# A change to a kernel

A Trainium2 kernel in raw Bass. Each change is traced through the code before it is run; then its result is given, and at the end why.

## The inputs

The reference program's inputs, by name, type and shape:

~~~text
L0_attn_x: float32 [2, 1024, 128]
L0_attn_Wq: float32 [128, 128]
L0_attn_bq: float32 [128]
L0_attn_Wk: float32 [128, 128]
L0_attn_bk: float32 [128]
L0_attn_Wv: float32 [128, 128]
L0_attn_bv: float32 [128]
L0_ffn_router_w: float32 [8, 128]
L0_ffn_w1: float32 [8, 128, 512]
L0_ffn_b1: float32 [8, 512]
L0_ffn_w2: float32 [8, 512, 128]
L0_ffn_b2: float32 [8, 128]
L0_c: float32 [2, 128]
L0_wmod: float32 [128, 768]
L1_attn_Wq: float32 [128, 1024]
L1_attn_Wk: float32 [128, 1024]
L1_attn_Wv: float32 [128, 1024]
L1_attn_Wo: float32 [1024, 128]
L1_attn_rel_emb: float32 [32, 16]
L1_ffn_wi: float32 [512, 128]
L1_ffn_bi: float32 [512]
L1_ffn_wo: float32 [128, 512]
L1_ffn_bo: float32 [128]
L1_ffn_lora_A: float32 [8, 16, 128]
L1_ffn_lora_B: float32 [8, 512, 16]
L1_ffn_gate_w: float32 [8, 128]
L1_ffn_gate_b: float32 [8]
L1_c: float32 [2, 128]
L1_wmod: float32 [128, 768]
~~~

## The kernel

This version passes the check below. Parts that the changes do not touch are left out, as marked.

~~~python
from contextlib import ExitStack
import numpy as np
import concourse.bass as bass
from concourse import mybir
F32 = mybir.dt.float32
F32R = mybir.dt.float32r
BF16 = mybir.dt.bfloat16
U32 = mybir.dt.uint32
ALU = mybir.AluOpType
ACT = mybir.ActivationFunctionType
AX = mybir.AxisListType
P = 128
B, S, D = 2, 1024, 128
TB = S // P
NT = B * TB
E = 8
F = 512
FC = F // P
N = B * S
CAP = -(-3 * N // (2 * E))
CT = CAP // P
H, DK = 16, 64
PAIRS = H // 2
R = 16
BUCKETS = 32
EPS = 1e-5
QK_SCALE = float(D) ** -0.5
NEG = -3.0e38
# ... lines 29 to 36 stand in the diff
    for col in range(VEC - 1):
        rel = col - (S - 1)
        n = abs(rel)
# ... lines 40 to 45 left out
def build(nc, rel_hot, L0_attn_x, L0_attn_Wq, L0_attn_bq, L0_attn_Wk, L0_attn_bk, L0_attn_Wv, L0_attn_bv,
# ... lines 47 to 50 left out
    with ExitStack() as ctx:
        ctx.enter_context(nc.allow_non_contiguous_dma(reason="small weight rearrangements"))
        def sb(name, shape, dt=F32):
            return ctx.enter_context(nc.sbuf_tensor(name, shape, dt))
        def ps(name, cols):
# ... lines 56 to 71 stand in the diff
        modc = sb("modc", [P, 2, 4, B])
        bst = sb("bst", [P, NT, 6])
# ... lines 74 to 95 stand in the diff
        w2 = part(arena, 4096, E * F).rearrange("p (e c d) -> p e c d", e=E, c=FC)
        slotT = part(arena, 8192, E * CAP)
        slot_rows = part(arena, 11264, E * CAP).rearrange("p (t d) -> p t d", t=E * CT)
        wmod = [part(arena, 14336, 768), part(arena, 15104, 768)]
        siluT = part(arena, 15872, 4)
        before = part(arena, 15876, 64).bitcast(BF16)
# ... lines 102 to 107 left out
        flat = strips[:, :, :, :].rearrange("p a h n -> p (a h n)")
# ... lines 109 to 111 left out
        w0T = part(flat, 3 * N + 384, 384).rearrange("p (w d) -> p w d", w=3)
        bvb = part(flat, 3 * N + 768, D)
        raw = part(flat, 0, 13 * P).rearrange("p (w d) -> p w d", w=13)
# ... lines 115 to 127 stand in the diff
        tmp = probsT[:, :, :, :, :].rearrange("p a h k q -> p (a h k) q")
        tmp1, tmp2 = tmp[:, 0:NT, :], tmp[:, NT:2 * NT, :]
        gates = mod[:, :, :, 0:4:3, :].rearrange("p l b m d -> p (l b) m d")
# ... lines 131 to 137 stand in the diff
        rows = V1[0:ROWS, 1, 0, :]
        vec_sb = arena[0:H, 8192:8192 + VEC]
        hot_sb = arena[32:32 + BUCKETS, 8192:8192 + VEC]
        rel_sb = arena[32:32 + BUCKETS, 8192 + VEC:8192 + VEC + H]
        zero_rows = part(arena, 11264, E * CAP)
        SC = [ps("SC0", 2 * 512), ps("SC1", 2 * 512)]
        PT = [ps("PTA", 512), ps("PTB", 512)]
        CX = ps("CX", 512)
        MI = ps("MI", 512)
        CX0 = [CX[:, 0:P], MI[:, 0:P]]
        four = [PT[0][:, :], PT[1][:, :], CX[:, :], MI[:, :]]
        four_sc = [SC[0][:, 0:512], SC[0][:, 512:1024], SC[1][:, 0:512], SC[1][:, 512:1024]]
        sems = {}
        def ev(name):
            if name not in sems:
                sems[name] = ctx.enter_context(nc.semaphore("s_" + name))
            return sems[name]
# ... lines 155 to 158 left out
        def bc_tiles(ap, n):
            return ap.unsqueeze(1).to_broadcast([ap.shape[0], n, ap.shape[1]])
        def tiles(b):
            return slice(b * TB, (b + 1) * TB)
        fills0 = [(kind, b, half) for b in range(B) for kind in "qkv" for half in range(2)]
# ... lines 164 to 322 stand in the diff
                    ins = pe.matmul(bank[:, t * P:(t + 1) * P], hT[:, at + t * P:at + (t + 1) * P], wpair[:, 2, :],
                                    start=True, stop=True)
            else:
                for n, (hp, wp) in enumerate(((0, 0), (1, 0), (0, 1))):
                    rhs = h_parts[hp][:, at:at + CK]
                    if kind == "q":
# ... lines 329 to 397 stand in the diff
            sp.dma_start(rows[C_B1:C_B1 + 32, :], L0_ffn_b1.rearrange("e (c f) -> (e c) f", c=FC)).then_inc(ev("ld_rows"), 16)
            sp.dma_start(rows[C_BQ:C_BQ + 1, :], L0_attn_bq.unsqueeze(0)).then_inc(ev("ld_rows"), 16)
            sp.dma_start(rows[C_BK:C_BK + 1, :], L0_attn_bk.unsqueeze(0)).then_inc(ev("ld_rows"), 16)
# ... lines 401 to 416 left out
            sp.dma_start(b2b, L0_ffn_b2.unsqueeze(0).to_broadcast([P, E, D])).then_inc(ev("ld_b2"), 16)
            sp.wait_ge(ev("zeros"), 1)
            sp.dma_start(slots_in[0:E * CAP, :].rearrange("(p r) d -> p (r d)", p=P), zero_rows).then_inc(ev("slots_zeroed"), 16)
            sp.wait_ge(ev("vec_ready"), 4)
# ... lines 421 to 430 stand in the diff
                sp.dma_start(slot_rows[:, at:at + E * CT // 2, :],
                             slots_in[at * P:(at + E * CT // 2) * P, :].rearrange("(t p) d -> p t d", p=P)).then_inc(ev("slots_loaded%d" % half), 16)
            for e in range(E):
# ... lines 434 to 452 stand in the diff
            for c in range(FC):
                sp.dma_start(raw[:, LB + c, :].rearrange("f (e r) -> f e r", e=E),
                             L1_ffn_lora_B[:, c * P:(c + 1) * P, :].rearrange("e f r -> f e r")).then_inc(ev("ld_ffn"), 16)
            sp.dma_start(bob, L1_ffn_bo.unsqueeze(0).to_broadcast([P, D])).then_inc(ev("ld_ffn"), 16)
            sp.dma_start(gbb, L1_ffn_gate_b.unsqueeze(0).to_broadcast([P, E])).then_inc(ev("ld_ffn"), 16)
# ... lines 458 to 465 left out
        def _(pool):
            steps = [0]
            def link(ins):
                steps[0] += 1
                ins.then_inc(ev("pool_step"), 1)
                pool.wait_ge(ev("pool_step"), steps[0])
# ... lines 472 to 484 left out
            pool.iota(iota_n, [[P, NT]], base=E * CAP, channel_multiplier=1,
                      allow_small_or_imprecise_dtypes=True).then_inc(ev("consts"), 1)
# ... lines 487 to 492 stand in the diff
                link(pool.tensor_tensor(tmp2[:, tiles(b), :], tmp2[:, tiles(b), :], bc_tiles(mod[:, 0, b, 1, :], TB), ALU.add))
            pool.wait_ge(ev("slots_zeroed"), 16)
            pool.wait_ge(ev("slot_numbers"), 1)
            for t in range(NT):
                pool.indirect_dma_start(slots_in, bass.IndirectOffsetOnAxis(ap=slot_s[:, t:t + 1], axis=0),
                                        tmp2[:, t, :], None).then_inc(ev("scattered"), 16)
            pool.wait_ge(ev("ld_pair"), 48)
            pool.tensor_copy(wsplit[:, 0, :, :], wpair[:, 0:2, :]).then_inc(ev("w_high"), 1)
            pool.wait_ge(ev("w_high"), 1)
            pool.tensor_tensor(wsplit[:, 1, :, :], wpair[:, 0:2, :], wsplit[:, 0, :, :].bitcast(F32),
                               ALU.subtract).then_inc(ev("w_split"), 1)
            pool.wait_ge(ev("slots_stored"), 16 * E)
            for t in range(NT):
                pool.indirect_dma_start(tmp1[:, t, :], None, slots_out,
                                        bass.IndirectOffsetOnAxis(ap=slot_g[:, t:t + 1], axis=0)).then_inc(ev("gathered%d" % (t // 4)), 16)
            for k in range(4):
# ... lines 509 to 524 stand in the diff
                pool.tensor_tensor(w_parts[:, w, 1, :], full, w_parts[:, w, 0, :].bitcast(F32),
                                   ALU.subtract).then_inc(ev("ffn_w_split"), 1)
            for k in range(4):
                pool.wait_ge(ev("hT_ready"), 12 + k + 1)
                at = slice(k * 512, (k + 1) * 512)
                link(pool.tensor_copy(h_ffn[0][:, at], hT[:, at]))
                pool.tensor_tensor(h_ffn[1][:, at], hT[:, at], h_ffn[0][:, at].bitcast(F32),
                                   ALU.subtract).then_inc(ev("ffn_h_split"), 1)
        @block.scalar
        def _(act):
# ... lines 535 to 544 left out
            def norm_out(n, batches=(0, 1)):
# ... lines 546 to 548 left out
                for k in [2 * b + half for b in batches for half in range(2)]:
                    act.wait_ge(ev("h_turned"), 4 * n + k + 1)
                    act.activation(hT[:, k * 512:(k + 1) * 512], four_sc[k], ACT.Identity,
                                   scale=modc[:, layer, m + 1, k // 2:k // 2 + 1],
# ... lines 553 to 559 stand in the diff
                act.wait_ge(ev("mod_full"), k + 1)
                act.copy(mod[:, k // 2, k % 2, :, :].rearrange("p m d -> p (m d)"), four_sc[k]).then_inc(ev("mod_copied"), 1)
            norm_out(0)
            for k in range(4):
                act.wait_ge(ev("vec_full"), k + 1)
                act.mul(vec_sb[:, k * 512:(k + 1) * 512], four[k][0:H, :], -1.0).then_inc(ev("vec_ready"), 1)
            act.wait_ge(ev("gates_ready"), 1)
            n_qk = 0
            for f, (kind, b, half) in enumerate(fills0):
# ... lines 569 to 572 left out
                act.activation(dst[:, b * S + half * 512:b * S + half * 512 + 512], four[f % 4], ACT.Identity,
                               bias=cols[:, col:col + 1]).then_inc(ev("qk0_out"), 1)
                n_qk += 1
            for i in range(NT + 2):
                if i < NT:
# ... lines 578 to 581 left out
                    act.activation(probs[:, i % 2, 0:w], SC[i % 2][:, 0:w], ACT.Exp, bias=nmax[:, i % 4:i % 4 + 1],
                                   scale=QK_SCALE, accum_out=rsum[:, i % 8:i % 8 + 1]).then_inc(ev("exp0"), 1)
# ... lines 584 to 599 left out
            for e in range(E):
                for c in range(FC):
# ... lines 602 to 604 left out
                    act.activation(gelu[:, e % 2, c, 0:CAP], four_sc[c][:, 0:CAP], ACT.Gelu,
                                   bias=cols[:, e * FC + c:e * FC + c + 1]).then_inc(ev("gelu_out"), 1)
            norm_roots(2, (0,))
            norm_out(2, (0,))
            for c in range(6):
                act_chunk(act, 0, c)
# ... lines 611 to 626 stand in the diff
            act.wait_ge(ev("logits_shifted"), 2)
            act.activation(rt[:, 1, :, :], rt[:, 0, :, :], ACT.Exp).then_inc(ev("router_exp"), 1)
            for k in range(4):
                act.wait_ge(ev("low_full"), k + 1)
                if k >= 1:
                    act.wait_ge(ev("masked"), 2 * k)
                act.copy(lowrank[0], MI[:, :]).then_inc(ev("low_ready"), 1)
                for j in range(2):
                    for c in range(FC):
# ... lines 636 to 639 left out
                        act.activation(act_r[:, j, c, :], four_sc[n % 4], ACT.Relu,
                                       bias=cols[:, C_BI + c:C_BI + c + 1]).then_inc(ev("relu_out"), 1)
        @block.vector
        def _(dve):
            steps = [0]
            def link(ins):
                steps[0] += 1
                ins.then_inc(ev("dve_step"), 1)
                dve.wait_ge(ev("dve_step"), steps[0])
            tt, ts, red = dve.tensor_tensor, dve.tensor_scalar, dve.tensor_reduce
# ... lines 650 to 652 left out
            tt(siluT, siluT, cols[:, C_C:C_C + 4], ALU.mult).then_inc(ev("silu_ready"), 1)
            def norm_variance(n, b):
# ... lines 655 to 657 left out
                ts(st[:, 2, tiles(b)], mv[:, tiles(b), 1], EPS, None, ALU.add).then_inc(ev("var_ready"), 1)
            def norm_stats(n, batches=(0, 1)):
# ... lines 660 to 665 stand in the diff
                    norm_variance(n, b)
            def norm_rows(n, batches=(0, 1)):
                for b in batches:
                    dve.wait_ge(ev("var_ready"), 2 * n + b + 1)
                    dve.wait_ge(ev("root_ready"), 2 * n + b + 1)
                    root, var = st[:, 3, tiles(b)], st[:, 2, tiles(b)]
                    link(dve.reciprocal(st[:, 4, tiles(b)], root))
                    link(tt(st[:, 4, tiles(b)], st[:, 4, tiles(b)], var, ALU.mult))
                    link(tt(st[:, 4, tiles(b)], st[:, 4, tiles(b)], root, ALU.add))
                    link(ts(st[:, 4, tiles(b)], st[:, 4, tiles(b)], 0.5, None, ALU.mult))
                    link(dve.reciprocal(st[:, 5, tiles(b)], st[:, 4, tiles(b)]))
                    for t in range(b * TB, b * TB + TB):
                        ins = ts(h[:, t, :], x[:, t, :], mv[:, t, 0:1], st[:, 5, t:t + 1], ALU.subtract, ALU.mult)
                        if t % 4 == 3:
                            ins.then_inc(ev("h_ready"), 1)
# ... lines 681 to 696 left out
            for f, (kind, b, half) in enumerate(fills0):
# ... lines 698 to 700 left out
                t0 = b * TB + 4 * half
# ... lines 702 to 796 left out
            for c in range(3):
                dve_chunk(dve, 0, c)
# ... lines 799 to 820 stand in the diff
                                          op0=ALU.mult, op1=ALU.add))
            first_max(st[:, 5, :], rt[:, 3, :, :])
            link(tt(rt[:, 3, :, :], rt[:, 3, :, :], rt[:, 2, :, :], ALU.subtract))
            ts(st[:, 4, :], st[:, 5, :], 1.0, None, ALU.mult).then_inc(ev("hot2_ready"), 1)
# ... lines 825 to 861 left out
        def _(pe):
            mm = pe.matmul
# ... lines 864 to 882 left out
            for layer in range(2):
                for n, m in enumerate((0, 1, 3, 4)):
                    at = 64 + layer * 8 + n * 2
# ... lines 886 to 904 left out
            for f, (kind, b, half) in enumerate(fills0):
# ... lines 906 to 909 left out
                at = b * S + half * 512
# ... lines 911 to 1016 left out
            pe.wait_ge(ev("h_split"), 2)
            for c in range(6):
# ... lines 1019 to 1048 stand in the diff
                for c in range(FC):
                    if k >= 1:
                        pe.wait_ge(ev("relu_out"), 8 * k - 3 + c)
# ... lines 1052 to 1113 left out
~~~

## The check

Each version is built for the chip and then run in the instruction-level simulator with its race detector on. The run must end, and the outputs must be finite and agree with the reference within bounds. A version can fail by a data race, a semaphore race, a deadlock, NaN or inf, wrong values, a read of memory that it has not written, or a refusal by the build. The simulator fills memory that was never written with NaN and refuses most reads of bytes that still belong to an earlier tile.

## Change 1, to the kernel above

~~~diff
--- before.py
+++ after.py
@@ -29,8 +29,11 @@
 VEC = 2048
 STRIP = S + (TB - 1) * P
 CK = 512
-STEPS = 4 * TB
-UNIT = 2 * TB
+UNITS = PAIRS * B
+TILES = UNITS * TB
+GROUPS = TILES // 2
+FILLS = TILES // 4
+RING = 3
 ROWS = 64
 def rel_one_hot():
     hot = np.zeros((BUCKETS, VEC), np.float32)
@@ -56,16 +59,17 @@
             return ctx.enter_context(nc.psum_tensor(name, [P, cols], F32))
         slots_in = nc.dram_tensor("slots_in", (E * CAP + N, D), F32, kind="Internal").ap()
         slots_out = nc.dram_tensor("slots_out", (E * CAP, D), F32, kind="Internal").ap()
-        x_saved = nc.dram_tensor("x_saved", (N, D), F32, kind="Internal").ap().rearrange("(t p) d -> p t d", p=P)
         bias_vec = nc.dram_tensor("bias_vec", (H, VEC), F32, kind="Internal")
-        with nc.sbuf_tensor("x", [P, NT, D], F32) as x:
-            pass
+        x = sb("x", [P, NT, D])
         h_high = sb("h_high", [P, N], F32R)
-        with nc.sbuf_tensor("arena", [P, PAIRS * N], F32) as arena:
-            pass
-        sb("arena_head", [P, (PAIRS - 1) * N])
         h_low = sb("h_low", [P, N], F32R)
         h_parts = (h_high, h_low)
+        with nc.sbuf_tensor("arena", [P, 8 * N], F32) as arena:
+            pass
+        soft = sb("soft", [P, RING, 2, S])
+        PTs = sb("PTs", [P, 2, 2, TB, 2 * P])
+        ctxs = sb("ctxs", [P, 4, 2 * P])
+        w_parts = sb("w_parts", [P, 2, 2, CK], F32R)
         hT = sb("hT", [P, N])
         ident = sb("ident", [P, P])
         mod = sb("mod", [P, 2, B, 4, D])
@@ -74,22 +78,23 @@
         mv = sb("mv", [P, NT, 2])
         cols = sb("cols", [P, ROWS])
         probs = sb("probs", [P, 2, S])
-        probsT = sb("probsT", [P, 2, 2, TB, P])
-        QS = sb("QS", [P, 2, 2, S], F32R)
-        KS = sb("KS", [P, 2, 2, 2, S], F32R)
-        stage = sb("stage", [P, 4, CK], F32R)
+        qk0 = sb("qk0", [P, 4, S], F32R)
+        with nc.sbuf_tensor("probsT", [P, 2, 2, TB, P], F32) as probsT:
+            pass
+        qk1 = sb("qk1", [P, 4, S], F32R)
+        qk = (qk0, qk1)
         V1 = sb("V1", [P, 2, TB, P])
         wpair = sb("wpair", [P, 3, P])
         wsplit = sb("wsplit", [P, 2, 2, P], F32R)
         strips = sb("strips", [P, 2, 2, STRIP])
-        Rsb = sb("Rsb", [P, 2, P])
-        nmax = sb("nmax", [P, 4])
+        Rsb = sb("Rsb", [P, 1, P])
+        nmax = sb("nmax", [P, 2 * RING])
         rsum = sb("rsum", [P, 8])
-        rinv = sb("rinv", [P, 4])
-        rwide = sb("rwide", [P, 2, 2, DK])
+        rinv = sb("rinv", [P, 2 * RING])
+        woall = sb("woall", [P, PAIRS, D])
+        wog = sb("wog", [P, B, PAIRS, D])
         st = sb("st", [P, 8, NT])
         iota8 = st[:, 1, 0:E]
-        ctxT = arena[:, :].rearrange("p (a n) -> p a n", a=PAIRS)
         def part(region, at, n):
             return region[:, at:at + n]
         w1 = part(arena, 0, E * F).rearrange("p (e f) -> p e f", e=E)
@@ -115,13 +120,9 @@
         wT = part(flat, 13 * P, 13 * P).rearrange("p (w d) -> p w d", w=13)
         bob = part(flat, 26 * P, D)
         gbb = part(flat, 27 * P, E)
-        woall = part(flat, 28 * P, PAIRS * D).rearrange("p (a d) -> p a d", a=PAIRS)
-        w_parts = stage[:, :, :].rearrange("p (w a) n -> p w a n", w=2)
-        q_flat = QS[:, :, :, :].rearrange("p b h n -> p (b h n)")
-        k_flat = KS[:, :, :, :, :].rearrange("p b h a n -> p (b h a n)")
-        h_ffn = [part(q_flat, 0, N), part(q_flat, N, N)]
-        lowrank = [part(k_flat, 0, 512), part(k_flat, 512, 512)]
-        masked = part(k_flat, 1024, 2048).rearrange("p (j a n) -> p j a n", j=2, a=2)
+        h_ffn = [qk0[:, 0:2, :].rearrange("p a n -> p (a n)"), qk0[:, 2:4, :].rearrange("p a n -> p (a n)")]
+        lowrank = [part(h_high, 0, 512), part(h_high, 512, 512)]
+        masked = h_low[:, :].rearrange("p (j a n) -> p j a n", j=2, a=2)
         passes = ((0, 0), (1, 0), (0, 1))
         hot_wide = part(flat, 0, 8 * P).rearrange("p (j t d) -> p j t d", j=2, t=4)
         h = probs[:, :, :].rearrange("p a (t d) -> p (a t) d", d=D)
@@ -131,7 +132,6 @@
         g_up, g_down, g_pos = [tmp[:, 8 * k:8 * k + 8, :].rearrange("p (a m) d -> p a m d", m=2) for k in range(3)]
         gelu = tmp[:, 0:24, :].rearrange("p (a c t) q -> p a c (t q)", a=2, c=FC)
         act_r = tmp.rearrange("p (a c t) q -> p a c (t q)", a=2, c=FC)
-        stage1 = tmp2.rearrange("p (w t) d -> p w (t d)", w=4).bitcast(F32R)
         b2b = V1[:, 0, :, :]
         rt = V1[:, 1, 1:7, :].rearrange("p a (t e) -> p a t e", e=E)
         causal = V1[:, 1, 7, :]
@@ -164,159 +164,69 @@
         def out_of(f):
             mine = [g for g in range(f + 1) if (fills0[g][0] == "v") == (fills0[f][0] == "v")]
             return ("v0_out" if fills0[f][0] == "v" else "qk0_out"), len(mine)
-        def load_strips(sp, copy, p):
-            sp.dma_start(strips[:, copy, :, :],
-                         bass.AP(bias_vec, p * (2 * VEC), [[1, P], [VEC, 2], [1, STRIP]])).then_inc(ev("strips%d" % copy), 16)
+        def load_strips(sp, p):
+            sp.dma_start(strips[:, p % 2, :, :],
+                         bass.AP(bias_vec, p * (2 * VEC), [[1, P], [VEC, 2], [1, STRIP]])).then_inc(ev("strips%d" % (p % 2)), 16)
         def load_weights(sp, p):
             for n, w in enumerate((L1_attn_Wq, L1_attn_Wk, L1_attn_Wv)):
                 sp.dma_start(wpair[:, n, :], w[:, bass.ts(p, P)]).then_inc(ev("ld_pair"), 16)
-        def stack_half(sp, u, half):
-            b, n = (u % 2, u) if isinstance(u, int) else (u[1], 2 * u[0] + u[1])
-            first = isinstance(u, int)
-            for k in ((1, 0) if first and half == 1 else (0, 1)):
-                sp.wait_ge(ev("low_out"), 4 * n + 2 * half + k + 1)
-                at = slice(half * 512, half * 512 + 512)
-                for hd in range(2):
-                    mine = slice(hd * DK, hd * DK + DK)
-                    for side in range(2):
-                        rows_ = slice(side * DK, side * DK + DK)
-                        if k == 0:
-                            sp.dma_start(QS[rows_, b, hd, at].bitcast(F32),
-                                         stage_of(u, half)[mine, side, :].bitcast(F32)).then_inc(
-                                             ev("first_q%d" % half if first else "stacked_q"), 16)
-                        else:
-                            sp.dma_start(KS[rows_, b, hd, :, at].bitcast(F32),
-                                         stage_of(u, half)[mine, 2:4, :].bitcast(F32)).then_inc(ev("stacked_k"), 16)
-        def pair_dma(sp, p, last=False):
-            sp.wait_ge(ev("scores"), STEPS * p)
-            for half in range(2):
-                stack_half(sp, (p, 1), half)
-            if last:
+        chunks = [("q", 0), ("k", 0), ("q", 1), ("k", 1), ("v", 0), ("v", 1)]
+        def middle(n):
+            u, i = n // TB, n % TB
+            if n < 0:
+                return "none", 0, 0
+            if n >= TILES:
+                return ("wo", FILLS - 1, 0) if n == TILES + 2 else ("none", 0, 0)
+            if u == UNITS - 1:
+                return {0: ("turn", 0, 0), 1: ("turn", 1, 0), 2: ("wo", FILLS - 3, 0), 3: ("turn", 2, 0), 4: ("turn", 3, 0),
+                        7: ("wo", FILLS - 2, 0)}.get(i, ("none", 0, 0))
+            if i < 6:
+                return "chunk", u + 1, i
+            if i == 6:
+                return ("wo", 2 * u - 1, 0) if u else ("none", 0, 0)
+            return "wo", 2 * u, 0
+        def chunk_bank(u, c):
+            return four[c % 4] if u == 0 else MI[:, :]
+        def act_chunk(act, u, c):
+            kind, q = chunks[c]
+            act.wait_ge(ev("proj_full"), 6 * u + c + 1)
+            if kind == "v":
+                if u >= 2:
+                    act.wait_ge(ev("pv_done"), 4 * (u - 1))
+                act.copy(V1[:, u % 2, 4 * q:4 * q + 4, :].rearrange("p t d -> p (t d)"), chunk_bank(u, c)).then_inc(ev("high_out"), 1)
                 return
-            sp.wait_ge(ev("proj_full"), 12 * p + 12)
-            load_weights(sp, p + 1)
-            sp.wait_ge(ev("nmax_done"), STEPS * p + UNIT)
-            load_strips(sp, 0, p + 1)
-            for half in range(2):
-                stack_half(sp, (p + 1, 0), half)
-            sp.wait_ge(ev("nmax_done"), STEPS * p + STEPS)
-            load_strips(sp, 1, p + 1)
-        chunks = [("q", 0), ("k", 0), ("q", 1), ("k", 1), ("v", 0), ("v", 1)]
-        def chunk_bank(u, c):
-            return four[c % 4] if isinstance(u, int) else MI[:, :]
-        def stage_of(u, q):
-            return stage1 if isinstance(u, int) and q == 1 else stage[:, :, :]
-        def has_chunk(i, last):
-            return i < STEPS and i % 2 == 0 and i % UNIT < 12 and not (last and i >= UNIT)
-        def act_chunk(act, u, c):
-            b, n = (u % 2, u) if isinstance(u, int) else (u[1], 2 * u[0] + u[1])
-            kind, q = chunks[c]
-            act.wait_ge(ev("proj_full"), 6 * n + c + 1)
-            if kind == "v":
-                act.copy(V1[:, b, 4 * q:4 * q + 4, :].rearrange("p t d -> p (t d)"), chunk_bank(u, c)).then_inc(ev("high_out"), 1)
-                return
-            k = 0 if kind == "q" else 2
-            if not isinstance(u, int):
-                if kind == "k":
-                    act.wait_ge(ev("stacked_k"), 64 * (2 * n + q))
-                elif isinstance(n, int) and n == 1 and q == 0:
-                    act.wait_ge(ev("first_q0"), 64)
-                else:
-                    act.wait_ge(ev("stacked_q"), 64 * (2 * n + q) - 128)
-            act.mul(stage_of(u, q)[:, k, :], chunk_bank(u, c), -1.0 if kind == "q" else 1.0).then_inc(ev("high_out"), 1)
-        def act_step(act, p, i, first=False, last=False):
-            n = STEPS * p + i
-            G = STEPS // 2
-            if i % 2 == 0 and not (first and i < 4) and i < STEPS + 4:
-                g = i // 2 - 2
-                act.wait_ge(ev("r_full"), G * p + g + 1)
-                if not (first and g < 2):
-                    act.wait_ge(ev("ctx_out"), G * p + g - 1)
-                act.copy(Rsb[:, g % 2, :], MI[:, 0:P]).then_inc(ev("r_out"), 1)
-            if not (first and i < 2) and i < STEPS + 2:
-                j = (i - 2) % STEPS
-                act.wait_ge(ev("ptA_full"), n - 1)
-                if first and i == 4:
-                    act.wait_ge(ev("first_q1"), 64)
-                if not (first and i < 6):
-                    act.wait_ge(ev("pv_done"), G * p + (i - 2) // 2 - 1)
-                act.copy(probsT[:, (j // 2) % 2, j % 2, 0:4, :].rearrange("p k q -> p (k q)"),
-                         PT[0][:, :]).then_inc(ev("ptA_out"), 1)
-            if i < STEPS:
-                act.wait_ge(ev("nmax_done"), n + 1)
-                if not (first and i < 2):
-                    act.wait_ge(ev("ptB_full"), n - 1)
-                act.activation(probs[:, i % 2, :], SC[i % 2][:, :], ACT.Exp, bias=nmax[:, i % 4:i % 4 + 1],
-                               scale=-1.0, accum_out=rsum[:, i % 4:i % 4 + 1]).then_inc(ev("exp_done"), 1)
-            if has_chunk(i, last):
-                act_chunk(act, (p + i // UNIT, (i // UNIT + 1) % 2), i % UNIT // 2)
-        def pair_act(act, p, first=False, last=False):
-            for i in range(STEPS):
-                act_step(act, p, i, first, last)
+            if u >= 2:
+                act.wait_ge(ev("scores"), 2 * TB * (u - 1))
+            act.mul(qk[u % 2][:, 0 if kind == "q" else 2, q * CK:(q + 1) * CK], chunk_bank(u, c),
+                    -1.0 if kind == "q" else 1.0).then_inc(ev("high_out"), 1)
         def dve_chunk(dve, u, c):
-            n = u if isinstance(u, int) else 2 * u[0] + u[1]
             kind, q = chunks[c]
             if kind == "v":
                 return
             k = 0 if kind == "q" else 2
-            dve.wait_ge(ev("high_out"), 6 * n + c + 1)
-            dve.scalar_tensor_tensor(out=stage_of(u, q)[:, k + 1, :], in0=chunk_bank(u, c), scalar=-1.0 if kind == "q" else 1.0,
-                                     in1=stage_of(u, q)[:, k, :].bitcast(F32), op0=ALU.mult, op1=ALU.subtract).then_inc(ev("low_out"), 1)
-        def dve_step(dve, p, i, first=False, last=False):
-            n = STEPS * p + i
-            if i % 2 == 0 and not (first and i < 6):
-                g = i // 2 - 3
-                dve.wait_ge(ev("r_out"), STEPS // 2 * p + g + 1)
-                dve.wait_ge(ev("pv_done"), STEPS // 2 * p + g + 1)
-                gg = g % (STEPS // 2)
-                pair = p if g >= 0 else p - 1
-                dve.tensor_tensor(arena[:, bass.ds(pair * N + gg * P, P)],
-                                  bass.AP(CX, P - 1, [[512, P], [-1, P]]),
-                                  bass.AP(Rsb, (g % 2) * P + P - 1, [[2 * P, P], [-1, P]]), ALU.mult).then_inc(ev("ctx_out"), 1)
-            if i < STEPS:
-                b, qt, hd = i // UNIT, (i % UNIT) // 2, i % 2
-                dve.wait_ge(ev("scores"), n + 1)
-                if i % UNIT == 0:
-                    dve.wait_ge(ev("strips%d" % b), 16 * (p + 1) if isinstance(p, int) else p * 16 + 16)
-                at = (TB - 1 - qt) * P
-                dve.sem_inc(ev("minimum_started"), 1)
-                dve.tensor_tensor_reduce(SC[hd][:, :], SC[hd][:, :], strips[:, b, hd, at:at + S], 1.0, 3.4e38,
-                                         ALU.add, ALU.min, nmax[:, i % 4:i % 4 + 1]).then_inc(ev("nmax_done"), 1)
-            if not (first and i < 2) and i < STEPS + 2:
-                j = (i - 2) % STEPS
-                dve.wait_ge(ev("ptB_full"), n - 1)
-                if first and i == 4:
-                    dve.wait_ge(ev("first_q1"), 64)
-                if not (first and i < 6):
-                    dve.wait_ge(ev("pv_done"), STEPS // 2 * p + (i - 2) // 2 - 1)
-                dve.tensor_copy(probsT[:, (j // 2) % 2, j % 2, 4:8, :].rearrange("p k q -> p (k q)"),
-                                PT[1][:, :]).then_inc(ev("ptB_out"), 1)
-            if has_chunk(i, last):
-                dve_chunk(dve, (p + i // UNIT, (i // UNIT + 1) % 2), i % UNIT // 2)
-            if i % 2 == 0 and not (first and i < 2) and i < STEPS + 2:
-                j = (i - 2) % 4
-                dve.wait_ge(ev("exp_done"), n)
-                if not (first and i < 6):
-                    dve.wait_ge(ev("r_full"), STEPS // 2 * p + i // 2 - 2)
-                dve.reciprocal(rinv[:, j:j + 2], rsum[:, j:j + 2]).then_inc(ev("rinv_small"), 1)
-                dve.wait_ge(ev("rinv_small"), STEPS // 2 * p + i // 2)
-                dve.tensor_copy(rwide[:, j // 2, :, :], rinv[:, j:j + 2].unsqueeze(2).to_broadcast([P, 2, DK])).then_inc(ev("rinv_done"), 1)
-        def pair_dve(dve, p, first=False, last=False):
-            for i in range(STEPS):
-                dve_step(dve, p, i, first, last)
+            dve.wait_ge(ev("high_out"), 6 * u + c + 1)
+            dve.scalar_tensor_tensor(out=qk[u % 2][:, k + 1, q * CK:(q + 1) * CK], in0=chunk_bank(u, c),
+                                     scalar=-1.0 if kind == "q" else 1.0,
+                                     in1=qk[u % 2][:, k, q * CK:(q + 1) * CK].bitcast(F32),
+                                     op0=ALU.mult, op1=ALU.subtract).then_inc(ev("low_out"), 1)
         def pe_chunk(pe, u, c):
-            b, n = (u % 2, u) if isinstance(u, int) else (u[1], 2 * u[0] + u[1])
             kind, q = chunks[c]
+            b = u % B
             if c == 0 and b == 0:
-                pe.wait_ge(ev("w_split"), (u[0] if not isinstance(u, int) else 0) + 1)
+                pe.wait_ge(ev("w_split"), u // B + 1)
             bank = chunk_bank(u, c)
-            if isinstance(u, int):
+            if u == 0:
                 if c >= 4:
                     pe.wait_ge(ev("low_out"), c - 3)
-            elif c >= 1 and chunks[c - 1][0] != "v":
-                pe.wait_ge(ev("low_out"), 4 * n + c)
+            elif c == 0:
+                pe.wait_ge(ev("low_out"), 4 * u)
+                pe.wait_ge(ev("high_out"), 6 * u)
+                if u >= 2:
+                    pe.wait_ge(ev("x_added"), 2 * (u - 2) + 1)
+            elif chunks[c - 1][0] != "v":
+                pe.wait_ge(ev("low_out"), 4 * u + c)
             else:
-                pe.wait_ge(ev("high_out"), 6 * n + c)
+                pe.wait_ge(ev("high_out"), 6 * u + c)
             at = b * S + q * CK
             if kind == "v":
                 for t in range(4):
@@ -329,69 +239,154 @@
                         rhs = bass.AP(h_parts[hp], at + P - 1, [[N, P], [P, CK // P], [-1, P]])
                     ins = pe.matmul(bank, wsplit[:, wp, "qk".index(kind), :], rhs, start=(n == 0), stop=(n == 2))
             ins.then_inc(ev("proj_full"), 1)
-        def pe_step(pe, p, i, first=False, last=False):
-            n = STEPS * p + i
-            G = STEPS // 2
-            if i < STEPS:
-                b, qt, hd = i // UNIT, (i % UNIT) // 2, i % 2
-                if first and i in (0, TB):
-                    pe.wait_ge(ev("first_q%d" % (i // TB)), 64)
-                elif i % UNIT == 0:
-                    pe.wait_ge(ev("stacked_q"), p * 256 + 128 * b)
-                if i % UNIT == 0:
-                    pe.wait_ge(ev("stacked_k"), p * 256 + 128 * (b + 1))
-                if not (first and i < 2):
-                    pe.wait_ge(ev("exp_done"), n - 1)
-                lhs = QS[:, b, hd, qt * P:(qt + 1) * P]
-                for k in range(2):
-                    for part_ in range(2):
-                        ins = pe.matmul(SC[hd][:, k * 512:(k + 1) * 512], lhs, KS[:, b, hd, part_, k * 512:(k + 1) * 512],
-                                        start=(part_ == 0), stop=(part_ == 1))
-                ins.then_inc(ev("scores"), 1)
-            if not (first and i < 2) and i < STEPS + 2:
-                j = (i - 2) % STEPS
-                pe.wait_ge(ev("exp_done"), n - 1)
-                for half in range(2):
-                    if not (first and i < 3):
-                        pe.wait_ge(ev("ptA_out" if half == 0 else "ptB_out"), n - 2)
-                    for t in range(4):
-                        ins = pe.transpose(PT[half][:, t * P:(t + 1) * P],
-                                           probs[:, j % 2, (4 * half + t) * P:(4 * half + t + 1) * P], ident[:, :])
-                    ins.then_inc(ev("ptA_full" if half == 0 else "ptB_full"), 1)
-            if has_chunk(i, last):
-                if not (first and i < 4):
-                    pe.wait_ge(ev("r_out"), G * p + i // 2 - 1)
-                pe_chunk(pe, (p + i // UNIT, (i // UNIT + 1) % 2), i % UNIT // 2)
-            if not (first and i < 4):
-                g, half = i // 2 - 2, i % 2
-                gg = g % G
-                vb = gg // TB
-                pe.wait_ge(ev("ptA_out" if half == 0 else "ptB_out"), STEPS * p + 2 * g + 2)
-                if half == 0 and not (first and g < 1):
-                    pe.wait_ge(ev("ctx_out"), G * p + g)
+        def pe_scores(pe, n):
+            u, i = n // TB, n % TB
+            if i == 0:
+                pe.wait_ge(ev("low_out"), 4 * u + 4)
+            if n == 0:
+                pe.wait_ge(ev("hT_ready"), 12)
+            else:
+                pe.wait_ge(ev("nmax_done"), 2 * n)
+            for k in range(2):
+                for m, (qp, kp) in enumerate(((0, 2), (0, 3), (1, 2))):
+                    for hd in range(2):
+                        mine = slice(hd * DK, hd * DK + DK)
+                        ins = pe.matmul(SC[hd][:, k * CK:(k + 1) * CK], qk[u % 2][mine, qp, i * P:(i + 1) * P],
+                                        qk[u % 2][mine, kp, k * CK:(k + 1) * CK], start=(m == 0), stop=(m == 2))
+                        if k == 1 and m == 2:
+                            ins.then_inc(ev("scores"), 1)
+        def pe_turn(pe, n, hd):
+            m = 2 * n + hd
+            if m == 0:
+                pe.wait_ge(ev("high_out"), 6)
+            pe.wait_ge(ev("scaled"), m + 1)
+            for half in range(2):
+                pe.wait_ge(ev("ptA_out" if half == 0 else "ptB_out"), m)
                 for t in range(4 * half, 4 * half + 4):
-                    for hd in range(2):
-                        ins = pe.matmul(CX[hd * DK:(hd + 1) * DK, 0:P],
-                                        V1[:, vb, t, hd * DK:(hd + 1) * DK], probsT[:, gg % 2, hd, t, :],
-                                        start=(t == 0), stop=(t == TB - 1))
-                if half == 1:
-                    ins.then_inc(ev("pv_done"), 1)
-            if i % 2 == 1 and not (first and i < 3) and i < STEPS + 3:
-                g = (i - 3) // 2
-                pe.wait_ge(ev("rinv_done"), G * p + g + 1)
-                if has_chunk((i - 1) % STEPS if i < STEPS else STEPS, last):
-                    c, n6 = (i % UNIT) // 2, 2 * p + i // UNIT + 1
-                    if c < 4:
-                        pe.wait_ge(ev("low_out"), 4 * n6 + c + 1)
-                    else:
-                        pe.wait_ge(ev("high_out"), 6 * n6 + c + 1)
-                if not (first and g < 1):
-                    pe.wait_ge(ev("r_out"), G * p + g)
-                pe.transpose(MI[:, 0:P], rwide[:, g % 2, :, :].rearrange("p h d -> p (h d)"),
-                             ident[:, :]).then_inc(ev("r_full"), 1)
-        def pair_pe(pe, p, first=False, last=False):
-            for i in range(STEPS):
-                pe_step(pe, p, i, first, last)
+                    ins = pe.transpose(PT[half][:, (t % 4) * P:(t % 4 + 1) * P], soft[:, n % RING, hd, t * P:(t + 1) * P],
+                                       ident[:, :])
+                ins.then_inc(ev("ptA_full" if half == 0 else "ptB_full"), 1)
+        def pe_values(pe, g, half):
+            pe.wait_ge(ev("ptA_out" if half == 0 else "ptB_out"), 4 * g + 4)
+            if half == 0:
+                pe.wait_ge(ev("ctx_out"), g)
+            vb = g // 4 % 2
+            for t in range(4 * half, 4 * half + 4):
+                for hd in range(2):
+                    ins = pe.matmul(CX[hd * DK:(hd + 1) * DK, 0:2 * P], V1[:, vb, t, hd * DK:(hd + 1) * DK],
+                                    PTs[:, g % 2, hd, t, :], start=(t == 0), stop=(t == TB - 1))
+            if half == 1:
+                ins.then_inc(ev("pv_done"), 1)
+        def pe_wo(pe, k):
+            u = k // 2
+            pe.wait_ge(ev("ctx_out"), 2 * k + 2)
+            pe.wait_ge(ev("x_added"), k)
+            pe.wait_ge(ev("high_out"), 6 * min(u + 2, UNITS))
+            if k >= FILLS - 2:
+                pe.wait_ge(ev("wT_ready"), 4)
+            for t in range(4):
+                ins = pe.matmul(MI[:, t * P:(t + 1) * P], ctxs[:, (2 * k + t // 2) % 4, (t % 2) * P:(t % 2 + 1) * P],
+                                wog[:, u % B, u // B, :], start=True, stop=True)
+            ins.then_inc(ev("wo_full"), 1)
+        def pe_weights(pe, j):
+            if j == 0:
+                pe.wait_ge(ev("ld_ffn"), 16 * 9)
+                pe.wait_ge(ev("x_added"), FILLS - 3)
+            else:
+                pe.wait_ge(ev("wT_ready"), j)
+            if j == 2:
+                pe.wait_ge(ev("x_added"), FILLS - 2)
+            for w in range(4 * j, min(4 * j + 4, 13)):
+                ins = pe.transpose(MI[:, (w % 4) * P:(w % 4 + 1) * P], raw[:, w, :], ident[:, :])
+            ins.then_inc(ev("ffn_turned"), 1)
+        def pe_slot(pe, n):
+            if n + 2 < TILES:
+                pe_scores(pe, n + 2)
+            if 0 <= n < TILES:
+                pe_turn(pe, n, 0)
+            what, a, c = middle(n)
+            if what == "chunk":
+                pe_chunk(pe, a, c)
+            elif what == "wo":
+                pe_wo(pe, a)
+            elif what == "turn":
+                pe_weights(pe, a)
+            if 0 <= n < TILES:
+                pe_turn(pe, n, 1)
+            if 2 <= n < TILES + 2:
+                pe_values(pe, (n - 2) // 2, n % 2)
+        def act_turned(act, n, hd):
+            act.wait_ge(ev("ptA_full"), 2 * n + hd + 1)
+            if n >= 4:
+                act.wait_ge(ev("pv_done"), n // 2 - 1)
+            act.copy(PTs[:, n // 2 % 2, hd, 0:4, (n % 2) * P:(n % 2 + 1) * P],
+                     PT[0][:, :].rearrange("p (t q) -> p t q", t=4)).then_inc(ev("ptA_out"), 1)
+        def act_exp(act, n, hd):
+            j = 2 * (n % RING) + hd
+            act.wait_ge(ev("nmax_done"), 2 * n + hd + 1)
+            act.activation(soft[:, n % RING, hd, :], soft[:, n % RING, hd, :], ACT.Exp, bias=nmax[:, j:j + 1],
+                           scale=-1.0, accum_out=rsum[:, j:j + 1]).then_inc(ev("exp_done"), 1)
+        def act_slot(act, n):
+            if n >= 4 and n % 2 == 0:
+                g = (n - 4) // 2
+                act.wait_ge(ev("pv_done"), g + 1)
+                if g >= 4:
+                    act.wait_ge(ev("wo_full"), (g - 4) // 2 + 1)
+                act.copy(ctxs[:, g % 4, :].rearrange("p (t q) -> p t q", t=2),
+                         bass.AP(CX, P - 1, [[512, P], [P, 2], [-1, P]])).then_inc(ev("ctx_out"), 1)
+            if 0 <= n < TILES:
+                act_turned(act, n, 0)
+            what, a, c = middle(n)
+            if what == "chunk":
+                act_chunk(act, a, c)
+            elif what == "turn":
+                act.wait_ge(ev("ffn_turned"), a + 1)
+                w = min(4, 13 - 4 * a)
+                act.copy(wT[:, 4 * a:4 * a + w, :].rearrange("p w d -> p (w d)"), MI[:, 0:w * P]).then_inc(ev("wT_ready"), 1)
+            if 0 <= n < TILES:
+                act_turned(act, n, 1)
+            if n + 2 < TILES:
+                act_exp(act, n + 2, 0)
+                act_exp(act, n + 2, 1)
+        def dve_biased(dve, n, hd):
+            u, i = n // TB, n % TB
+            m, j = 2 * n + hd, 2 * (n % RING) + hd
+            dve.wait_ge(ev("scores"), m + 1)
+            if n % (B * TB) == 0:
+                dve.wait_ge(ev("strips%d" % (u // B % 2)), 16 * (u // B // 2 + 1))
+            if n >= RING:
+                dve.wait_ge(ev("ptB_full"), m - 2 * RING + 1)
+            at = (TB - 1 - i) * P
+            dve.tensor_tensor_reduce(soft[:, n % RING, hd, :], SC[hd][:, :], strips[:, u // B % 2, hd, at:at + S], 1.0, 3.4e38,
+                                     ALU.add, ALU.min, nmax[:, j:j + 1]).then_inc(ev("nmax_done"), 1)
+        def dve_turned(dve, n, hd):
+            dve.wait_ge(ev("ptB_full"), 2 * n + hd + 1)
+            if n >= 4:
+                dve.wait_ge(ev("pv_done"), n // 2 - 1)
+            dve.tensor_copy(PTs[:, n // 2 % 2, hd, 4:8, (n % 2) * P:(n % 2 + 1) * P],
+                            PT[1][:, :].rearrange("p (t q) -> p t q", t=4)).then_inc(ev("ptB_out"), 1)
+        def dve_slot(dve, n):
+            if 0 <= n + 1 < TILES:
+                j = 2 * ((n + 1) % RING)
+                dve.wait_ge(ev("exp_done"), 2 * (n + 2))
+                dve.reciprocal(rinv[:, j:j + 2], rsum[:, j:j + 2]).then_inc(ev("rinv_done"), 1)
+            if n + 2 < TILES:
+                dve_biased(dve, n + 2, 0)
+            if 0 <= n < TILES:
+                dve_turned(dve, n, 0)
+            if n + 2 < TILES:
+                dve_biased(dve, n + 2, 1)
+            if 0 <= n < TILES:
+                dve_turned(dve, n, 1)
+            what, a, c = middle(n)
+            if what == "chunk":
+                dve_chunk(dve, a, c)
+            elif what == "wo":
+                u = a // 2
+                t0 = u % B * TB + 4 * (a % 2)
+                dve.wait_ge(ev("wo_full"), a + 1)
+                dve.tensor_tensor(x[:, t0:t0 + 4, :], x[:, t0:t0 + 4, :], MI[:, :].rearrange("p (t d) -> p t d", d=D),
+                                  ALU.add).then_inc(ev("x_added"), 1)
         block = ctx.enter_context(nc.Block())
         @block.sync
         def _(sp):
@@ -421,10 +416,11 @@
             sp.dma_start(bias_vec.ap(), vec_sb).then_inc(ev("vec_stored"), 16)
             sp.wait_ge(ev("vec_stored"), 16)
             load_weights(sp, 0)
+            sp.dma_start(woall[:, :, :], L1_attn_Wo.rearrange("(a p) d -> p a d", p=P)).then_inc(ev("ld_wo"), 16)
             sp.wait_ge(ev("pv0"), NT)
             sp.wait_ge(ev("scores0"), NT)
-            load_strips(sp, 0, 0)
-            load_strips(sp, 1, 0)
+            load_strips(sp, 0)
+            load_strips(sp, 1)
             sp.wait_ge(ev("scattered"), 16 * NT)
             for half in range(2):
                 at = half * E * CT // 2
@@ -434,19 +430,12 @@
                 sp.wait_ge(ev("expert_out"), e + 1)
                 sp.dma_start(slots_out[e * CAP:(e + 1) * CAP, :].rearrange("(t p) d -> p t d", p=P),
                              slot_rows[:, e * CT:(e + 1) * CT, :]).then_inc(ev("slots_stored"), 16)
-            for b in range(B):
-                sp.wait_ge(ev("x_quarter"), 2 * b + 2)
-                sp.dma_start(x_saved[:, tiles(b), :], x[:, tiles(b), :]).then_inc(ev("x_saved%d" % b), 16)
-            for half in range(2):
-                stack_half(sp, 0, half)
-            pair_dma(sp, 0)
-            with sp.Fori(1, PAIRS - 1) as p:
-                pair_dma(sp, p)
-            pair_dma(sp, PAIRS - 1, last=True)
-            sp.wait_ge(ev("proj_full"), 12 * PAIRS)
-            sp.dma_start(x[:, :, :], x_saved).then_inc(ev("x_back"), 16)
-            sp.wait_ge(ev("nmax_done"), STEPS * PAIRS)
-            sp.dma_start(woall, L1_attn_Wo.rearrange("(a p) d -> p a d", p=P)).then_inc(ev("ld_wo"), 16)
+            for p in range(1, PAIRS):
+                sp.wait_ge(ev("proj_full"), 12 * p)
+                load_weights(sp, p)
+                sp.wait_ge(ev("nmax_done"), 2 * B * TB * p)
+                if p + 1 < PAIRS:
+                    load_strips(sp, p + 1)
             sp.dma_start(raw[:, WI:WI + FC, :], L1_ffn_wi.rearrange("(c p) d -> p c d", p=P)).then_inc(ev("ld_ffn"), 16)
             sp.dma_start(raw[:, LA, :], L1_ffn_lora_A.rearrange("e r d -> (e r) d")).then_inc(ev("ld_ffn"), 16)
             sp.dma_start(raw[:, WO:WO + FC, :], L1_ffn_wo.rearrange("d (c f) -> d c f", c=FC)).then_inc(ev("ld_ffn"), 16)
@@ -487,6 +476,10 @@
             pool.iota(iota_c, [[CAP, E]], base=0, channel_multiplier=0,
                       allow_small_or_imprecise_dtypes=True).then_inc(ev("consts"), 1)
             pool.memset(zero_rows, 0.0).then_inc(ev("zeros"), 1)
+            pool.wait_ge(ev("ld_wo"), 16)
+            pool.wait_ge(ev("gates_ready"), 1)
+            for b in range(B):
+                pool.tensor_tensor(wog[:, b, :, :], woall[:, :, :], bc_tiles(mod[:, 1, b, 0, :], PAIRS), ALU.mult).then_inc(ev("wog_ready"), 1)
             for b in range(B):
                 pool.wait_ge(ev("h_ready"), 4 + 2 * b + 2)
                 link(pool.tensor_tensor(tmp2[:, tiles(b), :], h[:, tiles(b), :], bc_tiles(mod[:, 0, b, 2, :], TB), ALU.mult))
@@ -509,16 +502,20 @@
                 pool.wait_ge(ev("h_high"), k + 1)
                 pool.tensor_tensor(h_low[:, k * 512:(k + 1) * 512], hT[:, k * 512:(k + 1) * 512], h_high[:, k * 512:(k + 1) * 512].bitcast(F32),
                                    ALU.subtract).then_inc(ev("h_split"), 1)
-            with pool.Fori(1, PAIRS) as p:
-                pool.wait_ge(ev("ld_pair"), 48 * p + 48)
-                pool.wait_ge(ev("proj_full"), 12 * p)
-                pool.sem_inc(ev("split_started"), 1)
-                pool.tensor_copy(wsplit[:, 0, :, :], wpair[:, 0:2, :]).then_inc(ev("w_high"), 1)
-                pool.wait_ge(ev("w_high"), p + 1)
-                pool.sem_inc(ev("split_started"), 1)
-                pool.tensor_tensor(wsplit[:, 1, :, :], wpair[:, 0:2, :], wsplit[:, 0, :, :].bitcast(F32),
-                                   ALU.subtract).then_inc(ev("w_split"), 1)
-            pool.wait_ge(ev("wT_ready"), 2)
+            for n in range(TILES):
+                pool.wait_ge(ev("rinv_done"), n + 1)
+                for hd in range(2):
+                    j = 2 * (n % RING) + hd
+                    pool.tensor_scalar(soft[:, n % RING, hd, :], soft[:, n % RING, hd, :], rinv[:, j:j + 1], None,
+                                       ALU.mult).then_inc(ev("scaled"), 1)
+                if n % (B * TB) == TB - 1 and n // (B * TB) + 1 < PAIRS:
+                    p = n // (B * TB) + 1
+                    pool.wait_ge(ev("ld_pair"), 48 * p + 48)
+                    pool.tensor_copy(wsplit[:, 0, :, :], wpair[:, 0:2, :]).then_inc(ev("w_high"), 1)
+                    pool.wait_ge(ev("w_high"), p + 1)
+                    pool.tensor_tensor(wsplit[:, 1, :, :], wpair[:, 0:2, :], wsplit[:, 0, :, :].bitcast(F32),
+                                       ALU.subtract).then_inc(ev("w_split"), 1)
+            pool.wait_ge(ev("wT_ready"), 4)
             for w, at in enumerate((WI, LB)):
                 full = wT[:, at:at + FC, :].rearrange("p c d -> p (c d)")
                 link(pool.tensor_copy(w_parts[:, w, 0, :], full))
@@ -553,7 +550,6 @@
                                    bias=modc[:, layer, m, k // 2:k // 2 + 1]).then_inc(ev("hT_ready"), 1)
                     if n == 2:
                         act.wait_ge(ev("hT_ready"), 4 * n + k + 1)
-                        act.wait_ge(ev("x_saved%d" % (k // 2)), 16)
                         act.copy(h_high[:, k * 512:(k + 1) * 512], hT[:, k * 512:(k + 1) * 512]).then_inc(ev("h_high"), 1)
             norm_roots(0)
             for k in range(4):
@@ -611,16 +607,9 @@
                 if c == 0:
                     norm_roots(2, (1,))
             norm_out(2, (1,))
-            pair_act(act, 0, first=True)
-            with act.Fori(1, PAIRS - 1) as p:
-                pair_act(act, p)
-            pair_act(act, PAIRS - 1, last=True)
-            for i in range(STEPS, STEPS + 5):
-                act_step(act, PAIRS - 1, i)
+            for n in range(-2, TILES + 3):
+                act_slot(act, n)
             norm_roots(3, (0,))
-            act.wait_ge(ev("ffn_turned"), 1)
-            act.copy(wT[:, 0:8, :].rearrange("p w d -> p (w d)"), SC[0][:, :]).then_inc(ev("wT_ready"), 1)
-            act.copy(wT[:, 8:13, :].rearrange("p w d -> p (w d)"), SC[1][:, 0:640]).then_inc(ev("wT_ready"), 1)
             norm_out(3, (0,))
             norm_roots(3, (1,))
             norm_out(3, (1,))
@@ -660,6 +649,8 @@
                 for b in batches:
                     if n == 0:
                         dve.wait_ge(ev("ld_x%d" % b), 16)
+                    if n == 3:
+                        dve.wait_ge(ev("x_added"), FILLS - 2 + 2 * b)
                     for t in range(b * TB, b * TB + TB):
                         ins = dve.bn_stats(bst[:, t, :], x[:, t, :])
                     link(ins)
@@ -799,22 +790,13 @@
             norm_rows(2, (1,))
             for c in range(3, 6):
                 dve_chunk(dve, 0, c)
-            pair_dve(dve, 0, first=True)
-            with dve.Fori(1, PAIRS - 1) as p:
-                pair_dve(dve, p)
-            pair_dve(dve, PAIRS - 1, last=True)
-            for i in range(STEPS, STEPS + 6):
-                dve_step(dve, PAIRS - 1, i)
-            dve.wait_ge(ev("x_back"), 16)
-            for k in range(4):
-                dve.wait_ge(ev("wo_full"), k + 1)
-                y = tmp1[:, 0:4, :]
-                tt(y, four[k].rearrange("p (t d) -> p t d", d=D), bc_tiles(mod[:, 1, k // 2, 0, :], 4), ALU.mult).then_inc(ev("wo_out"), 1)
-                dve.wait_ge(ev("wo_out"), k + 1)
-                link(tt(x[:, 4 * k:4 * k + 4, :], x[:, 4 * k:4 * k + 4, :], y, ALU.add))
-                if k % 2 == 1:
-                    norm_stats(3, (k // 2,))
-                    norm_rows(3, (k // 2,))
+            for n in range(-2, TILES + 3):
+                dve_slot(dve, n)
+                if n == TILES - 1:
+                    norm_stats(3, (0,))
+                    norm_rows(3, (0,))
+            norm_stats(3, (1,))
+            norm_rows(3, (1,))
             router_probs(1)
             first_max(st[:, 7, :], rt[:, 2, :, :])
             link(dve.scalar_tensor_tensor(out=rt[:, 0, :, :], in0=rt[:, 2, :, :], scalar=-2.0, in1=rt[:, 0, :, :],
@@ -1019,30 +1001,12 @@
                 pe_chunk(pe, 0, c)
             norm(2, (1,))
             pe.wait_ge(ev("h_split"), 4)
-            pe.wait_ge(ev("low_out"), 4)
-            pe.wait_ge(ev("high_out"), 6)
-            pair_pe(pe, 0, first=True)
-            with pe.Fori(1, PAIRS - 1) as p:
-                pair_pe(pe, p)
-            pair_pe(pe, PAIRS - 1, last=True)
-            for i in range(STEPS, STEPS + 4):
-                pe_step(pe, PAIRS - 1, i)
-            pe.wait_ge(ev("ctx_out"), STEPS // 2 * PAIRS)
-            pe.wait_ge(ev("ld_wo"), 16)
-            for k in range(4):
-                for t in range(4):
-                    for a in range(PAIRS):
-                        lhs = ctxT[:, a, (4 * k + t) * P:(4 * k + t + 1) * P]
-                        ins = mm(four[k][:, t * P:(t + 1) * P], lhs, woall[:, a, :], start=(a == 0), stop=(a == PAIRS - 1))
-                ins.then_inc(ev("wo_full"), 1)
-            pe.wait_ge(ev("ld_ffn"), 16 * 9)
-            for n in range(13):
-                ins = pe.transpose(SC[n // 8][:, (n % 8) * P:(n % 8) * P + P], raw[:, n, :], ident[:, :])
-            ins.then_inc(ev("ffn_turned"), 1)
-            pe.wait_ge(ev("wT_ready"), 2)
+            pe.wait_ge(ev("wog_ready"), 2)
+            for n in range(-2, TILES + 3):
+                pe_slot(pe, n)
             for b in range(B):
                 norm(3, (b,))
-                pe.wait_ge(ev("wo_out"), 4)
+                pe.wait_ge(ev("x_added"), FILLS)
                 logits(1, C_GW, (b,))
             def base(k):
                 pe.wait_ge(ev("ffn_h_split"), k + 1)
~~~

### Trace

1. Hunks, in order.
 - Constants: UNITS 16, TILES 128, GROUPS 64, FILLS 32, RING 3.
 - Buffers: `x` is kept; `arena` (64 KiB) is overlaid by soft/PTs/ctxs/w_parts; `probsT` is overlaid by `qk1`; `qk0`, `woall`, `wog` are new; Rsb, nmax, rinv are resized.
 - Views: `h_ffn` in qk0, `lowrank` in h_high, `masked` in h_low.
 - Helpers: a slot pipeline replaces the steps (SC, PT, CX, MI; scores, nmax_done, exp_done, rinv_done, scaled, ptA/ptB, pv_done, ctx_out, wo_full, x_added).
 - sync: ld_wo early, unrolled pairs, no x_saved. Pool: wog, scaling, splits. ACT, DVE, PE: slots -2..130, norm 3 interleaved, wT_ready up to 4.

2. Space. Up to w_parts: 8192·3 + 24576 + 32768 + 4096 + 8192 = 94208 B. hT, ident, mod, modc, bst, mv, cols and probs bring 120128; qk0 and qk1 152896; V1, wpair, wsplit and strips (30720) 195392; Rsb and scalars 195984; woall and wog 208272; st 208784. The old list, with QS 16384, KS 32768 and stage 8192, comes to about 218.5 KB and builds. The new total is smaller, so space closes.

3. Overlays. In arena floats: soft 0..6144, PTs 6144..14336, ctxs 14336..15360, w_parts 15360..17408. Does a late reader of w1, w2 or slot_rows meet a write? Gathers wait `slots_stored` 16*E, and layer 0 must be combined into x before norm 2 and so before DVE slot -2. `qk1` covers tmp exactly (16384 B each); unit 1 writes it in slot 0, after norm 2. `act_r` returns to tmp after unit 15's scores. Closed.

4. Strips. The final pair, 7, uses copy 1. raw, wT, bob and gbb reach float 27*128+8 = 3464, inside copy 0 (3840). sync has waited `nmax_done` 2*16*7 = 224, all of pair 6. `load_strips(p+1)` overwrites the copy of pair p-1 after nmax_done 32p. Wait `16 * (u // B // 2 + 1)`: pair 2 wants 32 on strips0, its second load. Closed.

5. Weights. Load p waits proj_full 12p; pool splits after tile 16(p-1)+7. Pair 1: unit 1's chunks run in slots 0..5, giving proj_full 12; pool splits after tile 7; PE chunk (2,0) in slot 8 waits w_split 2. No cycle. PE reads `wpair[:, 2, :]` behind w_split, behind ld_pair.

6. Scores. Operands are partitions 0..63 or 64..127, two row tiles. The Trainium skill's PSUM page warns that different row tiles must not write one bank together. hd 0 goes to SC[0] and hd 1 to SC[1], different banks. Each `k` half is its own bank, with start only at m == 0. `nmax_done` 2n guards reuse; n = 0 waits hT_ready 12 for the norm's banks. The terms hi·hi, hi·lo, lo·hi are right, and q is negated to suit ALU.min and exp scale -1.

7. Ring of three. Tile n writes soft[n%3] after `ptB_full` m-5, which is the turn of tile n-3, same head; half 1 is last, so all eight transposes are read. That turn waited scaled, hence rinv and exp, so nmax is free too. rinv for n+3 is written in slot n+2, after biased(n+3) in slot n+1 waited for both heads of n. Tile 0: rinv in DVE slot -1, exp in ACT slot -2. Closed.

8. PTs and CX. Turned(n) waits pv_done n//2-1: n = 4 wants 1, group 0, finished by PE slot 3. Group 63 runs in PE slots 128 and 129 with ptB_out 256 from DVE slot 127. CX is rewritten only after ctx_out g. The two heads write separate quadrants, so their starts do not clear each other. ACT's reversed read starts at P-1 with +P for the second tile: in range.

9. Wo bookkeeping. wo 0 in slot 7; wo 1 and 2 in 14 and 15; wo 27 and 28 in 118 and 119; 29 in 122, 30 in 127, 31 in 130. Each fill occurs once. ctx_out for wo 0 is 2, from ACT slot 6; for wo 31 it is 64, from ACT slot 130. ctxs reuse: g = 6 in slot 16 waits wo_full 2, from slot 14. x tiles u%2*8 + 4*(a%2) match tiles 4k..4k+3.

10. MI. For k = 2u-1 in slot 8u+6, is `high_out` `6 * min(u + 2, UNITS)` too low? k//2 is u-1, so k = 1 waits 12, while unit 2's chunk 5 in slot 13 yields 18. The explicit wait does not cover that ACT read. But PE slot 14 first runs `pe_turn(pe, n, 0)`, which waits ptA_out 28; that is act_turned(13, 1), placed after act_chunk in ACT slot 13. The Trainium skill's PSUM page calls the ScalarE queue strict FIFO, and the increment fires on completion of the later copy. The read is ordered.

11. Same question for wo 29 after turn 1: it does not wait wT_ready 2. PE slot 122 waits ptA_out 244, given after ACT's wT copy in slot 121, and ctx_out 60, later still. Turn 2 waits x_added 30; turn 3 waits wT_ready 3; wo 30 and 31 wait wT_ready 4. Chunk (2,0) waits x_added 1, and chunk (15,0) waits 27, wo 26 of slot 111. Closed.

12. qk and V reuse. Unit 2 overwrites qk0 after scores 16, unit 0's two per tile. V of unit 2 waits pv_done 4. Unit 0's chunks in PT banks are guarded by high_out 6 before the first turn, and CX by low_out 4 before the first scores. Unit u+1's low parts end in slot 8u+3; its scores begin in slot 8u+6.

13. Deadlock over one middle slot n. PE scores(n+2) needs nmax of tile n+1 (DVE slot n-1). PE turn(n,0) needs scaled(n), from rinv in DVE slot n-1, from exp in ACT slot n-3's successor n-2. PE turn(n,1) needs ACT and DVE turned(n,0), whose preceding waits are met by scores(n+2) and turn(n,0). No backward edge.

14. Tail. After slot 127 DVE enters norm_rows(3, (0,)) and waits for a root from ACT, which comes after ACT slot 130. ACT slots 128..130 need pv_done 64 and wo_full 30, both free of DVE's later slots. PE's wo 31 needs x_added 31, given in DVE slot 127 before the norm. DVE then reaches slot 130. Batch 0 wants x_added 30 (wo 28 and 29 included), batch 1 wants 32. No cycle.

15. wog. Pool waits ld_wo and gates_ready, both from work not needing later Pool steps in the printed lines; PE waits wog_ready 2. SBUF only, so legal for GpSimd as far as memory goes. Folding the gate into Wo's columns is exact in algebra. DVE's removed `wo_out` and x_back waits go with their blocks.

16. Views at the end: h_ffn, lowrank and masked are F32R with the former sizes, and their old readers finished with attention. Layer 0's use of `Rsb`, now one slice, is in left-out lines; no verdict rests there.

17. Weighing: no fault found. The riskiest access is wo 2u-1 writing MI behind a count one unit short; `pe.wait_ge(ev("ptA_out" if half == 0 else "ptB_out"), m)` in the preceding turn closes it. The forecast is a pass.

Verdict before the run: it passes the check (chance of passing: 77 in 100).

### Result

The version passed the check. It also gave the right result on a Trainium2 chip.

## Why change 1 passed

A near version failed with a data race:

~~~text
RaceCondition: Single-core race (core 0)
READ(x) without proper synchronization with prior op WRITE(x) which is DVE instruction #1377, but this READ is only synchronized with DVE instructions through #1368.
Prior Instruction I-5492 : DVE TensorTensor wait:S[s_wo_full]>=32 out=[dt.float32@x_set+1536:[[2048, 128], [1, 512]]] in=[dt.float32@x_set+1536:[[2048, 128], [1, 512]], dt.float32@MI_set:[[512, 128], [1, 512]]] op=AluOpType.add  update:S[s_x_added]++1
Current Instruction I-5497 : DVE BNStats out=[dt.float32@bst_set+72:[[96, 128], [1, 6]]] in=[dt.float32@x_set+1536:[[2048, 128], [1, 128]]] 
~~~

From that version to this one:

~~~diff
--- before.py
+++ after.py
@@ -650,4 +650,6 @@
                     if n == 0:
                         dve.wait_ge(ev("ld_x%d" % b), 16)
+                    if n == 3:
+                        dve.wait_ge(ev("x_added"), FILLS - 2 + 2 * b)
                     for t in range(b * TB, b * TB + TB):
                         ins = dve.bn_stats(bst[:, t, :], x[:, t, :])
~~~

The easiest place to break is the hand-over from the last output-projection add to the final norm, both on DVE. At slot 130 `middle` returns `("wo", FILLS - 1, 0)`, so `dve_slot` adds MI into x with u = 15 and t0 = 8 + 4 = 12, raising `x_added` to 32. The next DVE work is `norm_stats(3, (1,))`, whose `bn_stats` reads tiles 8 to 15. What orders them is `dve.wait_ge(ev("x_added"), FILLS - 2 + 2 * b)`: 32 for batch 1, and 30 for batch 0, whose last add is wo 29.

The near version lacks only this `if n == 3` wait. Its message names the pair: I-5492, the add behind `s_wo_full>=32`, writing x from 1536 = 12 · 128, and I-5497, the BNStats of that tile, synchronized with DVE only through #1368 while the writer is #1377.

The deciding rule is that queue order does not make a same-engine read after write safe. The message enforces it, and the Trainium skill's Vector engine page measured stale reads of a just-written tile on trn2 despite the DRAIN. The near version on a chip: not run. The passing version was right on the chip.

The trace in hindsight. The forecast was right. The place the near version broke is touched only in step 14, "Batch 0 wants x_added 30", "batch 1 wants 32"; both counts are right, but they serve the deadlock question. The trace never asks whether the add in DVE slot 130 has finished before the next DVE `bn_stats` reads x, and step 17 ranks the MI write of wo 2u-1 as riskiest instead. Step 10's closure of that write recounts correctly: wait 12, needed 18, covered by `ptA_out` 28. Steps 15 and 16 leaned on left-out lines for `gates_ready` and layer 0's `Rsb`; the pass settles both for this run.

To carry over. When a change turns a read-modify-write of a buffer into the last act of a pipelined loop and the same Vector queue reads that buffer next, look for a wait on the writer's own completion count and recount it for each batch.
